# A change to a kernel

A Trainium2 kernel in raw Bass. Each change is traced through the code before it is run; then its result is given, and at the end why.

## The inputs

From the reference program:

~~~python
kernel_name = 'mk_gnn_ffn_d1_gnn_r8_6fe119'
~~~

The reference program's inputs, by name, type and shape:

~~~text
x: float32 [6250, 256]
src: int32 [200000]
dst: int32 [200000]
edge_attr_2: float32 [200000, 2]
L0_gnn_W_forward: float32 [64, 256]
L0_gnn_W_reverse: float32 [64, 256]
L0_gnn_attn_forward: float32 [1, 4, 64]
L0_ffn_gate_w: float32 [256, 16]
L0_ffn_gate_b: float32 [16]
L0_ffn_w1: float32 [16, 256, 512]
L0_ffn_b1: float32 [16, 512]
L0_ffn_w2: float32 [16, 512, 256]
L0_ffn_b2: float32 [16, 256]
L0_ffn_gamma: float32 [256]
L0_ffn_beta: float32 [256]
~~~

## The kernel

This version passes the check below. Parts that the changes do not touch are left out, as marked.

~~~python
from contextlib import ExitStack
import concourse.bass as bass
from concourse import mybir
F32 = mybir.dt.float32
BF16 = mybir.dt.bfloat16
I32 = mybir.dt.int32
U32 = mybir.dt.uint32
ALU = mybir.AluOpType
ACT = mybir.ActivationFunctionType
AX = mybir.AxisListType
ds = bass.ds
P = 128
# ... lines 13 to 16 left out
NT = -(-N // P)
# ... lines 18 to 22 left out
PARTS = [0, 3] + list(range(6, NT, 6)) + [NT]
NPART = len(PARTS) - 1
assert all(p % TRIPLE == 0 for p in PARTS[:-1])
MOST = max(b - a for a, b in zip(PARTS, PARTS[1:]))
assert NG * U == NT and NG % 2 == 1
EDGES = 200000
K = 8
CHUNK = K * P
RING = 4
EARLY = 3
NCH = -(-EDGES // (CHUNK * RING)) * RING
NIT = NCH // RING
# ... lines 35 to 40 left out
HOT = 3
NF = HOT * (NIT - 1)
# ... lines 43 to 47 left out
LEAD = 2
EXTRA = 8192
assert HOT <= EARLY < RING and NF % 3 == 0 and HALF <= NT - 2 * GP and KU * HEADS * W <= 512
MAXWIN = NP // W
MSG = HD + 1
COLS = HD + HEADS
ROW = 2 * COLS
# ... lines 55 to 63 left out
NJ = (2 * N + E * (P - 1)) // P + 1
# ... lines 65 to 73 left out
def after(eng, sem, count):
    if isinstance(count, int) and count <= 0:
        return
    eng.wait_ge(sem, count)
def settle(eng, turns):
    eng.sem_inc(turns, 1)
# ... lines 80 to 84 left out
def groups(eng, step):
    step(0)
    with eng.Fori(1, NG - 1) as i:
        step(i)
    step(NG - 1)
def alternate(eng, step):
    step(0, 0, 0)
    step(1, 1, 0)
    with eng.Fori(1, NG // 2) as k:
# ... lines 94 to 96 left out
def unrolled(eng, step):
    for i in range(NG):
        step(i, i % 2, i // 2)
def build(nc, x, src, src_hot, src_hot_t, dst, attr, w_fwd, w_rev, w_fwd_t, w_rev_t, attn_t, gate_w, gate_b,
          w1, b1, w2, b2, gamma, beta, out):
    table = nc.dram_tensor("node_table", (NP, ROW), F32).ap()
    keys = nc.dram_tensor("hot_keys", (HOT + NF, P), F32).ap()
    dispatched = nc.dram_tensor("dispatched", (SLOTS, XROW), F32).ap()
# ... lines 105 to 158 left out
def stage_edges(nc, tensors, g):
    block = g["block"]
    x, src, dst, attr, table, dispatched = (g[n] for n in ("x", "src", "dst", "attr", "table", "dispatched"))
    ident, ones, eps, iota_w, token_rows, acc, run_max, neg_shift = (
        g[n] for n in ("ident", "ones", "eps", "iota_w", "token_rows", "acc", "run_max", "neg_shift"))
    with ExitStack() as edges:
        esb, _, esem = tensors(edges)
        attr_all = esb("attr_all", [P, 2, NCH * K])
# ... lines 167 to 169 left out
        before = esb("before", [1, NCH], I32)
        behind = esb("behind", [P, NU])
        third = esb("third", [P, 3, NF])
        key = esb("key", [P, HOT, P])
        group_first = esb("group_first", [P, GP])
        key_ready = esem("keys_loaded")
        early_rows = esem("early_rows_gathered")
        s_x, hot_rows, keys = (g[n] for n in ("s_x", "hot_rows", "keys"))
        over_x = token_rows[:, :, :].rearrange("p t d -> p (t d)").bitcast(BF16)
        parts = over_x[:, 0:NT * 3 * ROW].rearrange("p (t m r) -> p t m r", t=NT, m=3)
        onehot = over_x[:, NT * 3 * ROW:NT * 3 * ROW + 2 * GP * P].rearrange("p (v g e) -> p v g e", v=2, g=GP)
        assert NT * 3 * ROW + 2 * GP * P <= 2 * NT * D and 3 * ROW * 2 <= D * 4
        index = esb("index", [P, RING, K], I32)
        rows = esb("rows", [P, RING, K, ROW])
        index_ready = [esem(f"index_ready{s}") for s in range(RING)]
        gathered = [esem(f"gathered{s}") for s in range(RING)]
        prepared = esem("edges_prepared")
        def gather(pool, s, ks, done):
            for k in ks:
                pool.indirect_dma_start(out=rows[:, s, k, :], out_offset=None, in_=table,
                                        in_offset=bass.IndirectOffsetOnAxis(ap=index[:, s, k:k + 1], axis=0))\
                    .then_inc(done, 16)
        with ExitStack() as ctx:
            sb, ps, sem = tensors(ctx)
            dst_i = dst_rel[:, :].bitcast(I32)
            attn_sb = sb("attn_sb", [HD, HEADS])
            w_all = sb("w_all", [P, KC, ROW])
            stats = sb("stats", [P, 2, MOST, 6])
            mv = sb("mv", [P, 3, MOST, 2])
            rstd = sb("rstd", [P, 4, MOST])
            lohi = sb("lohi", [P, 2, NU])
            x_tr = lohi[:, :, :].rearrange("p m n -> p (m n)")[:, 0:3 * 2 * D]\
                .rearrange("p (v w c n) -> p v w c n", v=3, w=2, c=KC)
            tab = rows[:, 0:EARLY, :, :].rearrange("p s k r -> p (s k r)")[:, 0:4 * MOST * ROW]\
                .rearrange("p (v u r) -> p v u r", v=4, u=MOST)
            spare = attr_all[:, :, :].rearrange("p d c -> p (d c)")
# ... lines 206 to 212 stand in the diff
            lohi_c = sb("lohi_c", [P, 2, 7])
            row = [lohi[0:1, 0, :], lohi[0:1, 1, :], behind[0:1, :]]
            chunk = rows[:, EARLY:RING, :, :].rearrange("p s k r -> p (s k r)")[0:1, 0:5 * NCH]\
                .rearrange("p (m c) -> p m c", m=5)
            span = before
            small = sb("small", [1, 16])
            p_xt = ps("p_xt", [P, 3, 512])
            p_tab = ps("p_tab", [P, 3, 512])
            p_a = ps("p_a", [P, 512])
            p_b = ps("p_b", [P, 512])
            p_c = p_xt[:, 2, :]
            p_d = p_tab[:, 2, :]
            s_edge = sem("destinations_and_edge_weights_loaded")
            s_w = sem("weights_loaded")
            s_ident = sem("ident_ready")
            s_chain = sem("dve_steps")
            s_eps = sem("eps_ready")
            s_bn = sem("stats_ready")
            s_mv = sem("mean_var_ready")
            s_sd = sem("deviation_ready")
            s_rstd = sem("rstd_ready")
            s_xt = sem("x_transposed")
            s_xtc = sem("x_t_copied")
            s_tab = sem("table_tile_done")
            s_tabc = [sem("table_tiles_copied_act"), sem("table_tiles_copied_dve")]
            s_max = sem("table_max_taken")
            s_stored = [sem(f"table_stored{v}") for v in range(4)]
            s_part = sem("table_parts_act")
            s_wp = sem("weight_steps_pe")
            s_wd = sem("weight_steps_dve")
            s_mp = sem("ranges_and_maxima_moved")
            s_lohi = sem("range_steps")
            s_ten = sem("maxima_columns")
            s_tenc = sem("maxima_reduced")
            s_shift = sem("shift_value")
            s_init = sem("pool_steps")
            s_hot = sem("one_hot_sources_moved")
            part_of = [max(i for i in range(NPART) if PARTS[i] <= t) for t in range(NT)]
            pairs = -(-NT // 2)
            triples = -(-NT // TRIPLE)
            def pair(q):
                return range(2 * q, min(2 * q + 2, NT))
            def triple(j):
                return range(TRIPLE * j, min(TRIPLE * j + TRIPLE, NT))
            def by_act(j):
                return j % 3 == 2
            def copied(n):
# ... lines 260 to 266 stand in the diff
                    act_steps += 1
                    high_at[i] = act_steps
# ... lines 269 to 282 stand in the diff
            @block.sync
            def _(sp):
                def load(i):
                    sp.dma_start(token_rows[:, PARTS[i]:PARTS[i + 1], 0:D], rows_of(x, i)).then_inc(s_x[i % 4], 16)
                for d, (nat, tr) in enumerate(((g["w_fwd"], g["w_fwd_t"]), (g["w_rev"], g["w_rev_t"]))):
                    sp.dma_start(w_nat[:, d, :], nat).then_inc(s_w, 16)
                    sp.dma_start(w_all[:, :, d * COLS:d * COLS + HD],
                                 tr.rearrange("(c p) f -> p c f", p=P)).then_inc(s_w, 16)
                sp.dma_start(attn_sb[:, :], g["attn_t"]).then_inc(s_w, 16)
                for i in range(NPART):
                    after(sp, s_x[i % 4], 16 * (i // 4))
                    load(i)
                    if i == 1:
                        sp.dma_start(hot_key[0:NF // 3, :, :].bitcast(I32),
                                     g["src_hot"].rearrange("(a b) p -> a b p", b=3)).then_inc(s_hot, 16)
                        sp.dma_start(third[:, 0, :].bitcast(I32), g["src_hot_t"]).then_inc(s_hot, 16)
                sp.dma_start(dst_i[:, :], dst).then_inc(s_edge, 16)
                for s in range(RING):
                    sp.dma_start(index[:, s, :], src[s]).then_inc(index_ready[s], 16)
                for i in range(NPART):
                    for copies, n in copied_part(i):
# ... lines 304 to 315 stand in the diff
                pool.wait_ge(s_init, 1)
                pool.affine_select(out=ident[:, :], in_=ident[:, :], compare_op=ALU.not_equal, fill=1.0,
                                   base=0, pattern=[[-1, P]], channel_multiplier=1).then_inc(s_ident, 1)
                pool.memset(ones[:, :], 1.0).then_inc(s_ident, 1)
                pool.iota(iota_w[:, :], pattern=[[1, W]], base=0, channel_multiplier=0,
                          allow_small_or_imprecise_dtypes=True).then_inc(s_ident, 1)
                pool.iota(group_first[:, :], pattern=[[P, GP]], base=0, channel_multiplier=1,
                          allow_small_or_imprecise_dtypes=True).then_inc(s_ident, 1)
                pool.memset(acc[:, 1:HEADS, :], 0.0).then_inc(s_init, 1)
                pool.wait_ge(s_hot, 32)
                source = hot_key[0:NF // 3, :, :]
                late = [hot_late[0:NF // 3, m, :, :] for m in range(2)]
                pool.tensor_copy(source, source.bitcast(I32)).then_inc(s_init, 1)
                pool.tensor_copy(third[:, 0, :], third[:, 0, :].bitcast(I32)).then_inc(s_init, 1)
                pool.wait_ge(s_init, 4)
                for m in range(2):
                    pool.tensor_scalar(late[m], source, float((m + 1) * GP * P), float(GP * P), ALU.is_ge, ALU.mult)\
                        .then_inc(s_init, 1)
                for m in range(2):
                    pool.tensor_scalar(third[:, m + 1, :], third[:, 0, :], float((m + 1) * GP * P), None, ALU.is_ge)\
                        .then_inc(s_init, 1)
                pool.wait_ge(s_init, 8)
                pool.tensor_tensor(source, source, late[0], ALU.subtract).then_inc(s_init, 1)
                pool.tensor_scalar(third[:, 0, :], third[:, 1, :], -1.0, 1.0, ALU.mult, ALU.add).then_inc(s_init, 1)
                pool.wait_ge(s_init, 10)
                pool.tensor_tensor(source, source, late[1], ALU.subtract).then_inc(s_init, 1)
                pool.tensor_tensor(third[:, 1, :], third[:, 1, :], third[:, 2, :], ALU.subtract).then_inc(s_init, 1)
                def part_of_parts(i, m):
# ... lines 344 to 365 stand in the diff
                    gather(pool, s, [KG], early_rows)
                for s in range(EARLY):
                    pool.wait_ge(index_ready[s], 16)
                    gather(pool, s, range(KG if s < HOT else K), gathered[s])
            @block.scalar
            def _(act):
                def copy(q):
                    n = len(pair(q))
                    act.wait_ge(s_xt, q + 1)
                    if q >= 3:
                        act.wait_ge(s_tab, (2 * q - 5) // TRIPLE + 1)
                    act.activation(x_tr[:, q % 3, 0:n, :, :].rearrange("p w c n -> p (w c n)"),
                                   p_xt[:, q % 3, 0:n * D], ACT.Copy).then_inc(s_xtc, 1)
                def table_copy(j):
                    i = part_of[TRIPLE * j]
                    act.wait_ge(s_tab, j + 1)
# ... lines 382 to 389 stand in the diff
                        last = act.activation(tab[:, i % 4, u, :], p_tab[:, j % 3, m * ROW:(m + 1) * ROW], ACT.Copy,
                                              scale=rstd[:, i % 4, u:u + 1])
                    last.then_inc(s_tabc[0], 1)
                def deviation(i):
                    n = PARTS[i + 1] - PARTS[i]
                    act.wait_ge(s_mv, i + 1)
                    if i >= 4:
                        for copies, m in copied_part(i - 4):
                            act.wait_ge(copies, m)
                    act.activation(rstd[:, i % 4, 0:n], mv[:, i % 3, 0:n, 1], ACT.Sqrt, bias=eps[:, 0:1])\
                       .then_inc(s_sd, 1)
                def high(i):
                    for copies, n in copied_part(i):
                        act.wait_ge(copies, n)
# ... lines 404 to 412 stand in the diff
                for q in range(pairs):
                    copy(q)
                    if q < 2:
                        deviation(q)
                        deviated = q + 1
                    while given < triples and -(-(TRIPLE * given + 1) // 2) + 2 <= q:
                        table_copy(given)
                        given += 3
                    if q >= 2 and deviated < NPART and 2 * q >= PARTS[deviated - 1]:
                        deviation(deviated)
                        deviated += 1
                    if kept < NPART and 2 * q >= PARTS[kept + 1] + 6:
                        high(kept)
                        if kept >= 2:
                            middle(kept - 2)
                        kept += 1
                while deviated < NPART:
                    deviation(deviated)
                    deviated += 1
                while given < triples:
                    table_copy(given)
                    given += 3
                for i in range(kept, NPART + 2):
                    if i < NPART:
                        high(i)
                    if i >= 2:
                        middle(i - 2)
            @block.tensor
            def _(pe):
                pe.wait_ge(s_ident, 1)
# ... lines 443 to 449 left out
                last.then_inc(s_wp, 1)
# ... lines 451 to 459 left out
                def product(t):
# ... lines 461 to 467 left out
                    for c in range(KC):
                        last = pe.matmul(p_tab[:, j % 3, m * ROW:(m + 1) * ROW], x_tr[:, q % 3, t % 2, c, :],
# ... lines 470 to 475 left out
                for c in range(KC):
                    last = pe.matmul(p_b[:, 0:ROW], ones[:, :], w_all[:, c, :], start=(c == 0), stop=(c == KC - 1))
                last.then_inc(s_wp, 1)
# ... lines 479 to 515 left out
            def _(dve):
# ... lines 517 to 525 left out
                dve.wait_ge(s_wp, 1)
                for d in range(2):
                    last = dve.tensor_copy(w_all[:, :, d * COLS + HD:(d + 1) * COLS],
                                           p_a[:, 2 * d * HEADS:2 * (d + 1) * HEADS]
                                           .rearrange("p (c h) -> p c h", c=KC))
                last.then_inc(s_wd, 1)
                link(dve.memset(stats[:, :, :, :], 0.0))
                dve.wait_ge(s_wp, 2)
                dve.scalar_tensor_tensor(out=w_all[:, :, :], in0=p_b[:, 0:ROW].unsqueeze(1)
                                         .broadcast_to([P, KC, ROW]), scalar=-1.0 / D, in1=w_all[:, :, :],
                                         op0=ALU.mult, op1=ALU.add).then_inc(s_wd, 1)
                by_unit = dst_rel[:, :].rearrange("p (c k) -> p c k", k=KU)
                def statistics(i, first, last):
                    dve.wait_ge(s_x[i % 4], 16 * (i // 4 + 1))
                    if first == 0:
                        after(dve, s_mv, i - 1)
                    for u in range(first, last):
                        dve.bn_stats(stats[:, i % 2, u, :], token_rows[:, PARTS[i] + u, :]).then_inc(s_bn, 1)
                def aggregate(i):
                    n = PARTS[i + 1] - PARTS[i]
                    dve.wait_ge(s_bn, PARTS[i + 1])
                    after(dve, s_sd, i - 2)
                    for u in range(n):
                        last = dve.bn_aggr(mv[:, i % 3, u, :], stats[:, i % 2, u, :])
                    last.then_inc(s_mv, 1)
                def inverse(i):
                    n = PARTS[i + 1] - PARTS[i]
                    dve.wait_ge(s_sd, i + 1)
                    dve.reciprocal(rstd[:, i % 4, 0:n], rstd[:, i % 4, 0:n]).then_inc(s_rstd, 1)
                def table_copy(j):
                    i, n = part_of[TRIPLE * j], len(triple(j))
                    u = TRIPLE * j - PARTS[i]
                    dve.wait_ge(s_tab, j + 1)
# ... lines 559 to 566 stand in the diff
                       .then_inc(s_tabc[1], 1)
                def largest(i):
# ... lines 569 to 579 stand in the diff
                    statistics(i, 0, PARTS[i + 1] - PARTS[i])
                    aggregate(i)
                inverse(0)
                for i in range(NPART):
                    mine = [j for j in range(PARTS[i] // TRIPLE, -(-PARTS[i + 1] // TRIPLE)) if not by_act(j)]
                    coming = PARTS[i + 3] - PARTS[i + 2] if i + 2 < NPART else 0
                    half = coming // 2
                    if coming:
                        statistics(i + 2, 0, half)
                    if mine:
                        table_copy(mine[0])
                    if i + 1 < NPART:
                        inverse(i + 1)
                    if coming:
                        statistics(i + 2, half, coming)
                        aggregate(i + 2)
                    for j in mine[1:]:
# ... lines 597 to 604 stand in the diff
                link(dve.tensor_copy(dst_rel[:, :], dst_i[:, :]))
                dve.tensor_reduce(lohi[:, 0, :], by_unit, AX.X, ALU.min).then_inc(s_lohi, 1)
                dve.tensor_reduce(lohi[:, 1, :], by_unit, AX.X, ALU.max).then_inc(s_lohi, 1)
                dve.wait_ge(s_edge, 32)
                for d in range(2):
                    dve.tensor_reduce(ten[:, 8 + d:9 + d], attr_all[:, d, :], AX.X, ALU.max,
                                      apply_absolute_value=True).then_inc(s_ten, 1)
                dve.wait_ge(s_mp, 1)
                for m, (of, op) in enumerate(((p_xt, ALU.min), (p_tab, ALU.max))):
                    dve.tensor_reduce(lohi_c[0:UB, m, :], of[0:UB, :, :].rearrange("p a (b q) -> p (a b) q", q=P)
                                      [:, 0:7, :], AX.X, op).then_inc(s_lohi, 1)
                dve.wait_ge(s_mp, 2)
                dve.tensor_reduce(ten_max[:, :], p_d[0:10, 0:P], AX.X, ALU.max).then_inc(s_tenc, 1)
                dve.wait_ge(s_mp, 3)
                for m, of in enumerate((p_xt, p_tab)):
                    dve.tensor_copy(row[m][:, 0:4 * UB], of[0:1, 0, 0:4 * UB])
                    dve.tensor_copy(row[m][:, 4 * UB:NU], of[0:1, 1, 0:3 * UB]).then_inc(s_lohi, 1)
                dve.wait_ge(s_lohi, 6)
                by_chunk = [row[m].rearrange("p (c u) -> p c u", u=UPC) for m in range(3)]
                base, most, widest, count, until = (chunk[:, m, :] for m in range(5))
                dve.tensor_copy(firsts[:, :], row[0])
                dve.tensor_reduce(base, by_chunk[0], AX.X, ALU.min)
                link(dve.tensor_reduce(most, by_chunk[1], AX.X, ALU.max))
                link(dve.tensor_tensor(by_chunk[2], by_chunk[0], base.unsqueeze(2).broadcast_to([1, NCH, UPC]),
                                       ALU.subtract))
                dve.sem_inc(s_lohi, 1)
                link(dve.tensor_tensor(row[1], row[1], row[0], ALU.subtract))
                link(dve.tensor_reduce(widest, by_chunk[1], AX.X, ALU.max))
                link(dve.tensor_scalar(widest, widest, float(W), None, ALU.is_ge))
                link(dve.tensor_tensor(most, most, base, ALU.subtract))
# ... lines 635 to 641 left out
                link(dve.tensor_tensor(until, until, count, ALU.subtract))
# ... lines 643 to 647 left out
                for h, (lo_b, behind_b) in enumerate(((p_a, p_c), (p_b, p_tab[:, 1, :]))):
                    half = slice(h * (NU // 2), (h + 1) * (NU // 2))
                    dve.tensor_tensor(by_unit[:, half, :], by_unit[:, half, :],
                                      lo_b[:, 0:NU // 2].unsqueeze(2).broadcast_to([P, NU // 2, KU]),
                                      ALU.subtract)
# ... lines 653 to 662 left out
                dve.wait_ge(s_init, 2)
                dve.tensor_copy(neg_shift[:, :], p_d[:, 2 * P:2 * P + 1]).then_inc(prepared, 1)
        with ExitStack() as ctx:
# ... lines 666 to 710 left out
            def chunks(eng, begin, step, begun=0):
# ... lines 712 to 714 left out
                with eng.Fori(1, NIT - 1) as it:
# ... lines 716 to 723 left out
            def arrived(c, s, it):
                return 16 * (K * it + (K_LAST if final(c) else K) if s >= HOT else KG * (it + 1))
            def all_rows(eng, c, s, it):
                eng.wait_ge(gathered[s], arrived(c, s, it))
                if s < HOT and isinstance(it, int) and it == 0:
                    eng.wait_ge(early_rows, 16 * HOT)
                elif s < HOT:
                    eng.wait_ge(hot_kept, 2 * (fill_of(s, it) + 1))
            def fill_of(s, it):
                return (it - 1) * HOT + s
            def coming(s, it, ahead):
                t, jt = (s + ahead) % RING, it + (s + ahead) // RING
                if t >= HOT or isinstance(jt, int) and not 0 < jt < NIT:
                    return None
                return fill_of(t, jt), t, jt
            def last_in_place(f, s):
                return f - (1, 3, 2)[s]
            def load(eng, ap, most):
                return nc.values_load_multi_w_load_instructions(
                    ap, engines=[eng.engine], min_val=0, max_val=most)[1]
# ... lines 744 to 752 left out
            def _(sp):
                def step(c, s, it, _):
                    after(sp, gathered[s], 16 * (K if s >= HOT else KG) * it)
                    if s < HOT:
                        sp.wait_ge(early_rows, 16 * HOT)
                    sp.dma_start(index[:, s, :], src[c] if isinstance(c, int)
                                 else src[ds(c, 1)].rearrange("a p k -> (a p) k")).then_inc(index_ready[s], 16)
                    if s == 1:
                        sp.wait_ge(hot_built, 2 * HOT * it)
                        sp.dma_start(key[:, :, :], keys[ds(it * HOT, HOT), :].partition_broadcast(P))\
# ... lines 763 to 765 left out
            def _(pool):
                def step(c, s, it, _):
# ... lines 768 to 771 left out
                    gather(pool, s, range(KG if s < HOT else K_LAST if final(c) else K), gathered[s])
                pool.wait_ge(prepared, 1)
                chunks(pool, lambda it: None, step, EARLY)
            @block.scalar
            def _(act):
                def step(c, s, it, _):
                    v = s % 2
                    after(act, rows_used, c)
                    act.activation(attr_p, attr_all[:, :, ds(c * K, K)], ACT.Copy)\
                       .then_inc(attr_ready, 1)
                    all_rows(act, c, s, it)
                    after(act, msg_ready, c - 1)
                    for k in range(K):
                        last = act.activation(p_part[:, v, k, :], rows[:, s, k, COLS:COLS + HD], ACT.Copy,
                                              scale=attr_all[:, 1, ds(c * K + k, 1)])
                    last.then_inc(rev_part, 1)
                    act.wait_ge(score_ready, c + 1)
                    after(act, val_ready, c)
                    act.activation(ex_p, score[:, v, :, :], ACT.Exp, bias=neg_shift[:, 0:1])\
                       .then_inc(exp_ready, 1)
                    if coming(s, it, 1):
                        keep_first(c + 1, *coming(s, it, 1))
                def keep_first(c, f, s, it):
                    act.wait_ge(hot_rows, f + 1)
                    after(act, rows_used, c - RING + 1)
                    act.activation(rows[:, s, KG, :], p_hot[:, s % 2, 0:ROW], ACT.Copy, scale=third[:, 0, ds(f, 1)])\
                       .then_inc(hot_third, 1)
                act.wait_ge(prepared, 1)
                act.wait_ge(s_init, 12)
                chunks(act, lambda it: None, step)
            @block.tensor
            def _(pe):
# ... lines 804 to 809 stand in the diff
                    sum_units(pe, p_win[:, :], hot_ex[:, :, :, :], UPC).then_inc(summed, 1)
                    with pe.If(loaded[s] > EXTRA - 1):
                        ahead, = load(pe, before[:, ds(c, 1)], NCH * (MAXWIN + 1))
                        with pe.Fori(0, loaded[s] >> 13) as j:
# ... lines 814 to 821 stand in the diff
                    for gr in ORDER:
                        if gr in (0, ORDER[HALF]):
                            pe.wait_ge(hot_built, 2 * (HOT + f) + 1 + (gr > 0))
                        width = len(range(gr, NT, GP))
                        for m in range(3):
                            last = pe.matmul(p_hot[:, s % 2, 0:width * ROW], onehot[:, s % 2, gr, :],
                                             parts[:, gr:NT:GP, m, :], start=(gr == 0 and m == 0),
                                             stop=(gr == ORDER[-1] and m == 2))
                    last.then_inc(hot_rows, 1)
                pe.wait_ge(s_init, parts_done)
                chunks(pe, begin, step)
            @block.vector
            def _(dve):
                def begin(it):
                    return load(dve, extras[:, ds(it * RING, RING)], EXTRA * (MAXWIN + 2))
                def first_of(word):
                    return nc.s_assert_within(word & (EXTRA - 1), 0, NP - 1)
                def add_window(psum, node):
                    to = acc[:, :, ds(node, W)]
# ... lines 841 to 846 stand in the diff
                    dve.tensor_tensor(part[:, :, :], rows[:, s, :, 0:COLS],
                                      attr_p[:, 0, :].unsqueeze(2).broadcast_to([P, K, COLS]), ALU.mult)\
                       .then_inc(fwd_part, 1)
                    dve.tensor_tensor(rev_p, rows[:, s, :, COLS + HD:ROW],
                                      attr_p[:, 1, :].unsqueeze(2).broadcast_to([P, K, HEADS]), ALU.mult)\
                       .then_inc(rows_used, 1)
                    if isinstance(c, int) and c == 0:
                        dve.wait_ge(s_iota, 1)
                    after(dve, val_ready, c)
                    dve.tensor_tensor(hot[:, :, :],
                                      dst_rel[:, ds(c * K, K)].unsqueeze(2).broadcast_to([P, K, W]),
                                      iota_p.unsqueeze(1).broadcast_to([P, K, W]), ALU.is_equal)\
                       .then_inc(hot_ready, 1)
                    dve.wait_ge(fwd_part, c + 1)
                    dve.wait_ge(rows_used, c + 1)
                    dve.tensor_tensor(raw[:, :, :], part[:, :, HD:COLS], rev_p, ALU.add).then_inc(raw_ready, 1)
                    dve.wait_ge(raw_ready, c + 1)
                    dve.scalar_tensor_tensor(out=score[:, v, :, :], in0=raw[:, :, :], scalar=0.2, in1=raw[:, :, :],
                                             op0=ALU.mult, op1=ALU.max).then_inc(score_ready, 1)
                    if not isinstance(c, int) or c > 0:
                        finish(c - 1, (s - 1) % RING)
                    dve.wait_ge(score_ready, c + 1)
                    after(dve, max_taken, c)
                    real = K_LAST if final(c) else K
                    dve.tensor_tensor(run_max[:, 0:real, :], run_max[:, 0:real, :], score[:, v, 0:real, :], ALU.max)\
                       .then_inc(max_taken, 1)
                    dve.wait_ge(rev_part, c + 1)
                    after(dve, summed, c)
                    dve.tensor_tensor(msg[:, :, 0:HD], part[:, :, 0:HD], p_part[:, v, :, :], ALU.add)\
                       .then_inc(msg_ready, 1)
                    dve.wait_ge(hot_ready, c + 1)
                    dve.wait_ge(exp_ready, c + 1)
                    dve.tensor_tensor(
                        hot_ex[:, :, :, :],
                        hot[:, :, :].unsqueeze(2).broadcast_to([P, K, HEADS, W]),
# ... lines 882 to 889 stand in the diff
                    dve.wait_ge(key_ready, 16 * it)
                    if not (isinstance(it, int) and it == 1 and s < 2):
                        dve.wait_ge(hot_rows, last_in_place(f, s) + 1)
                    for a, b in ((0, HALF), (HALF, GP)):
                        dve.tensor_tensor(onehot[:, s % 2, a:b, :],
                                          key[:, s, :].unsqueeze(1).broadcast_to([P, b - a, P]),
                                          group_p[:, a:b].unsqueeze(2).broadcast_to([P, b - a, P]), ALU.is_equal)\
                           .then_inc(hot_built, 1)
                def keep_others(f, s, it):
                    dve.wait_ge(hot_third, f + 1)
                    row = rows[:, s, KG, :]
                    for m in range(1, 3):
                        after(dve, hot_kept, 2 * f + m - 1)
                        dve.scalar_tensor_tensor(out=row, in0=p_hot[:, s % 2, m * ROW:(m + 1) * ROW],
                                                 scalar=third[:, m, ds(f, 1)], in1=row, op0=ALU.mult, op1=ALU.add)\
                           .then_inc(hot_kept, 1)
                def finish(c, s):
                    words = load(dve, firsts[:, ds(c * UPC, UPC)], NP - 1)
                    dve.wait_ge(summed, c + 1)
                    for u in range(UPC):
                        after(dve, added, c * UPC + u)
                        add_window(p_win[0:MSG, u * HEADS * W:(u + 1) * HEADS * W], words[u])\
                            .then_inc(added, 1)
                def extra_windows(c, s, word):
                    with dve.If(word > EXTRA - 1):
                        ahead, = load(dve, before[:, ds(c, 1)], NCH * (MAXWIN + 1))
                        here = dst_rel[:, ds(c * K, K)]
                        dve.tensor_scalar(rel_x[:, :], here, float(W), FAR, ALU.is_lt, ALU.mult)
                        dve.tensor_copy(iota_x[:, :], iota_w[:, :])
                        dve.drain()
# ... lines 920 to 943 left out
                dve.sem_inc(hot_built, 2 * HOT)
# ... lines 945 to 948 left out
                dve.wait_ge(s_init, 12)
                chunks(dve, begin, step)
                finish(NCH - 1, RING - 1)
def stage_nodes(nc, tensors, g):
# ... lines 953 to 963 left out
    with ExitStack() as ctx:
# ... lines 965 to 994 left out
        spare = sb("spare", [P, E * NT + (2 + E) * NJ])
        many = spare[:, 0:E * NT].rearrange("p (e t) -> p e t", e=E)
        start, row_f = (spare[:, E * NT + m * NJ:E * NT + (m + 1) * NJ] for m in range(2))
        ntile = sb("ntile", [P, E])
        ends = sb("ends", [P, E])
        cmp = spare[:, E * NT + 2 * NJ:E * NT + (2 + E) * NJ].rearrange("p (j e) -> p j e", e=E)
# ... lines 1001 to 1048 left out
        def reloaded(i):
            return g["s_x"][(NPART + i) % 4], 16 * ((NPART + i) // 4 + 1)
        @block.sync
        def _(sp):
            sp.dma_start(gate_w_sb[:, :, :], g["gate_w"].rearrange("(c p) e -> p c e", p=P)).then_inc(s_in, 16)
            sp.dma_start(gate_b_sb[:, :], g["gate_b"].partition_broadcast(P)).then_inc(s_in, 16)
            sp.wait_ge(g["hot_rows"], NF)
# ... lines 1056 to 1105 left out
        def _(act):
            act.wait_ge(s_top, 1)
            act.activation(eps4[:, :], top4[:, :], ACT.Exp, bias=neg_shift[0:HEADS, 0:1]).then_inc(s_eps, 1)
            def stage(i, a, b):
                for u in range(a, b):
                    t = i * U + u
                    after(act, s_gt, t - reuse(u, GB, U) + 1)
                    act.activation(staged[:, u % GB, :, :], acc[:, :, ds(t * P, P)], ACT.Copy).then_inc(s_st, 1)
            def totals(i):
                act.wait_ge(s_pre, i + 1)
                after(act, s_slot, STEPS * i)
                act.activation(total[:, :, 1:1 + G], p_n[:, 1, 0:E * G].rearrange("p (e g) -> p e g", g=G),
                               ACT.Copy).then_inc(s_tot, 1)
            def transposed(i):
                for u in range(U):
# ... lines 1121 to 1123 left out
                    act.activation(xt[:, u % 2, :, :],
                                   p_t[:, u % 2, 0:D].rearrange("p (c n) -> p c n", c=KC), ACT.Copy)\
# ... lines 1126 to 1220 left out
        def _(dve):
# ... lines 1222 to 1284 left out
            def best_two(i, v, k):
# ... lines 1286 to 1315 left out
                dve.tensor_tensor(xn[:, v, :, D + 2], best[:, :, 1], best[:, :, 0], ALU.subtract)
# ... lines 1317 to 1355 left out
            link(dve.tensor_tensor(region[:, :], total[:, :, 0], region[:, :], ALU.subtract))
# ... lines 1357 to 1366 left out
            link(dve.tensor_tensor(start[:, :], iota_j[:, :], start[:, :], ALU.subtract))
# ... lines 1368 to 1380 left out
def stage_experts(nc, tensors, g):
# ... lines 1382 to 1387 left out
    with ExitStack() as ctx:
# ... lines 1389 to 1426 left out
        def turns_of(eng, step):
            more, = nc.values_load_multi_w_load_instructions(more_turns[:, :], engines=[eng.engine],
# ... lines 1429 to 1431 left out
            with eng.Fori(1, more + 1) as i:
# ... lines 1433 to 1440 left out
        def load(eng, of, i, first, n, most=E - 1):
            return nc.values_load_multi_w_load_instructions(
                of[:, ds(i * R5 + first, n)], engines=[eng.engine], min_val=0, max_val=most)[1]
# ... lines 1444 to 1513 left out
        def _(act):
            def rows_t(j, u):
                act.wait_ge(s_t, j + 1)
                after(act, s_h, j - 1)
                act.activation(xt[:, u, :, :], p_x[:, u, 0:D].rearrange("p (c n) -> p c n", c=KC), ACT.Copy)\
# ... lines 1519 to 1539 left out
            def own_row(j, r):
                act.wait_ge(s_first, j + 1)
                after(act, s_ys, j - 1)
                act.activation(own[:, r % 2, :], xs[:, r, 0:D], ACT.Copy, scale=is_first[:, r:r + 1])\
# ... lines 1544 to 1593 left out
        def _(dve):
# ... lines 1595 to 1601 left out
            def front(j, r, i, e):
# ... lines 1603 to 1614 left out
                dve.scalar_tensor_tensor(out=change[:, r:r + 1], in0=odds[:, r:r + 1], scalar=1.0,
                                         in1=second[:, r:r + 1], op0=ALU.subtract, op1=ALU.mult)\
# ... lines 1617 to 1631 left out
            def step(j, r, i, last):
                if behind(r, last, 1):
                    e, = load(dve, expert_of_tile, i, r, 1)
                else:
                    e, coming = load(dve, expert_of_tile, i, r, 2)
                    front(j + 1, (r + 1) % R5, i + (r + 1) // R5, coming)
# ... lines 1638 to 1642 left out
    with ExitStack() as ctx:
# ... lines 1644 to 1713 left out
        def _(act):
            def second_rows(n):
                act.wait_ge(s_y0[n % LOADED], loaded(n))
                for m, t in enumerate(tiles[n][on_pool[n]:]):
                    z = first_sum[n] + m
                    after(act, s_zd, z - SUMS + 1)
                    act.activation(p_y1[:, z % SUMS, 0:D], y1[:, n % LOADED, t - spots[n], :], ACT.Copy)\
# ... lines 1721 to 1816 left out
def kernel(**inputs):
# ... lines 1818 to 1824 left out
    attr = np.pad(a["edge_attr_2"], ((0, pad), (0, 0)), mode="edge").reshape(NCH, K, P, 2).transpose(2, 3, 0, 1)
    arrays = {
        "x": np.pad(a["x"], ((0, NP - N), (0, 0))),
        "src": src,
        "src_hot": src.reshape(NIT, RING, P, K)[1:, 0:HOT, :, K - 1].reshape(NF, P),
        "src_hot_t": src.reshape(NIT, RING, P, K)[1:, 0:HOT, :, K - 1].reshape(NF, P).T,
        "dst": dst.reshape(P, NCH * K),
        "attr": attr.reshape(P, 2, NCH * K),
# ... lines 1833 to 1857 left out
~~~

## The check

Each version is built for the chip and then run in the instruction-level simulator with its race detector on. The run must end, and the outputs must be finite and agree with the reference within bounds. A version can fail by a data race, a semaphore race, a deadlock, NaN or inf, wrong values, a read of memory that it has not written, or a refusal by the build. The simulator fills memory that was never written with NaN and refuses most reads of bytes that still belong to an earlier tile. The race detector takes semaphore waits and drains, with what follows from them, as order. Queue order serves between TensorE's matmuls and transposes, except in the row-tile case below; on another engine it does not order a compute instruction's write after an earlier compute instruction's read, whatever the distance. It also counts as data races, when nothing orders them, two engines on one PSUM bank and 32-partition quadrant, reads included; two matmuls from different row tiles of one tiling mode into one bank and quadrant; and two Pool instructions in which different Q7 cores both read or both write the same 16 partitions, the cores being counted from each operand's start partition. A wait on an engine's compute instruction covers its earlier compute instructions. Most reads of SBUF or PSUM bytes last written under another tensor's name are refused, padding included.

## Change 1, to the kernel above

~~~diff
--- before.py
+++ after.py
@@ -206,7 +206,6 @@
             hot_key = spare[:, 0:3 * P].rearrange("p (b e) -> p b e", b=3)
             hot_late = spare[:, 3 * P:9 * P].rearrange("p (m b e) -> p m b e", m=2, b=3)
             w_nat = spare[0:HD, 9 * P:9 * P + 2 * D].rearrange("p (d n) -> p d n", d=2)
-            rest = spare[:, 9 * P:9 * P + 2 * MOST * ROW].rearrange("p (v u r) -> p v u r", v=2, u=MOST)
             tab_max = sb("tab_max", [P, 2, HEADS])
             ten = sb("ten", [P, 10])
             ten_max = sb("ten_max", [10, 1])
@@ -260,7 +259,17 @@
                 return (s_tabc[0], n // 3), (s_tabc[1], n - n // 3)
             def copied_part(i):
                 return copied(-(-PARTS[i + 1] // TRIPLE))
-            high_at, mid_at, rest_at, low_at = {}, {}, {}, {}
+            high_at, mid_at, low_at = {}, {}, {}
+            score_at, largest_at, rest_at, max_steps = {}, {}, {}, 0
+            for i in range(NPART + 1):
+                if i:
+                    score_at[i - 1], largest_at[i - 1] = max_steps + 1, max_steps + 2
+                    max_steps += 2
+                if i >= 2:
+                    max_steps += 1
+                    rest_at[i - 2] = max_steps
+            max_steps += 1
+            rest_at[NPART - 1] = max_steps
             act_steps, pool_steps = 0, 12
             for i in range(NPART + 2):
                 if i < NPART:
@@ -269,14 +278,18 @@
                 if i >= 2:
                     act_steps += 1
                     mid_at[i - 2] = act_steps
-            for i in range(NPART + 1):
-                if i < NPART:
-                    pool_steps += 1
-                    rest_at[i] = pool_steps
-                if i >= 1:
-                    pool_steps += 1
-                    low_at[i - 1] = pool_steps
+            for i in range(NPART):
+                pool_steps += 1
+                low_at[i] = pool_steps
             parts_done = pool_steps
+            def rest_of(i):
+                return tab[:, i % 4, 0:PARTS[i + 1] - PARTS[i], :]
+            def take_high(eng, i):
+                eng.wait_ge(s_stored[i % 4], 16 * (i // 4 + 1))
+                eng.wait_ge(s_part, high_at[i])
+                eng.wait_ge(s_max, largest_at[i])
+                eng.tensor_tensor(rest_of(i), rest_of(i), parts[:, PARTS[i]:PARTS[i + 1], 0, :], ALU.subtract)\
+                   .then_inc(s_max, 1)
             def rows_of(dram, i):
                 a, b = PARTS[i], PARTS[i + 1]
                 return dram[a * P:b * P, :].rearrange("(u p) d -> p u d", p=P)
@@ -304,12 +317,15 @@
                         sp.wait_ge(copies, n)
                     sp.dma_start(rows_of(table, i), tab[:, i % 4, 0:PARTS[i + 1] - PARTS[i], :])\
                       .then_inc(s_stored[i % 4], 16)
-                sp.wait_ge(s_init, 12)
-                sp.dma_start(keys[HOT:HOT + NF, :].rearrange("(a b) p -> a b p", b=3), hot_key[0:NF // 3, :, :]).then_inc(s_hot, 16)
-                sp.wait_ge(s_hot, 48)
-                sp.wait_ge(s_init, parts_done)
-                sp.wait_ge(s_edge, 16)
-                sp.dma_start(attr_all[:, :, :], attr).then_inc(s_edge, 16)
+                    if i == 2:
+                        sp.wait_ge(s_init, 12)
+                        sp.dma_start(keys[HOT:HOT + NF, :].rearrange("(a b) p -> a b p", b=3),
+                                     hot_key[0:NF // 3, :, :]).then_inc(s_hot, 16)
+                    if i == 3:
+                        sp.wait_ge(s_hot, 48)
+                        sp.wait_ge(s_wp, 1)
+                        sp.wait_ge(s_edge, 16)
+                        sp.dma_start(attr_all[:, :, :], attr).then_inc(s_edge, 16)
             @block.gpsimd
             def _(pool):
                 pool.memset(ident[:, :], 0.0).then_inc(s_init, 1)
@@ -344,22 +360,16 @@
                     return parts[:, PARTS[i]:PARTS[i + 1], m, :]
                 def low(i):
                     pool.wait_ge(s_part, mid_at[i])
-                    pool.wait_ge(s_init, rest_at[i])
-                    pool.tensor_tensor(part_of_parts(i, 2), rest[:, i % 2, 0:PARTS[i + 1] - PARTS[i], :],
-                                       part_of_parts(i, 1), ALU.subtract).then_inc(s_init, 1)
+                    pool.wait_ge(s_max, rest_at[i])
+                    pool.tensor_tensor(part_of_parts(i, 2), rest_of(i), part_of_parts(i, 1), ALU.subtract)\
+                        .then_inc(s_init, 1)
                 for i in range(NPART):
-                    n = PARTS[i + 1] - PARTS[i]
-                    pool.wait_ge(s_part, high_at[i])
-                    if i >= 2:
-                        pool.wait_ge(s_init, low_at[i - 2])
-                    pool.tensor_tensor(rest[:, i % 2, 0:n, :], tab[:, i % 4, 0:n, :], part_of_parts(i, 0),
-                                       ALU.subtract).then_inc(s_init, 1)
-                    if i >= 1:
-                        low(i - 1)
-                low(NPART - 1)
+                    if i == NPART - 1:
+                        take_high(pool, i)
+                    low(i)
                 for v in range(4):
                     pool.wait_ge(s_stored[v], 16 * ((NPART + 3 - v) // 4))
-                pool.wait_ge(s_max, 2 * NPART)
+                pool.wait_ge(s_max, max_steps)
                 pool.wait_ge(s_init, parts_done)
                 for s in range(HOT):
                     pool.wait_ge(index_ready[s], 16)
@@ -382,8 +392,8 @@
                     act.wait_ge(s_rstd, i + 1)
                     if i >= 4:
                         act.wait_ge(s_stored[i % 4], 16 * (i // 4))
-                        act.wait_ge(s_max, 2 * (i - 3))
-                        act.wait_ge(s_init, rest_at[i - 4])
+                        act.wait_ge(s_max, rest_at[i - 4])
+                        act.wait_ge(s_init, low_at[i - 4])
                     for t in triple(j):
                         u = t - PARTS[i]
                         m = t % TRIPLE
@@ -404,9 +414,8 @@
                     act.activation(parts[:, PARTS[i]:PARTS[i + 1], 0, :], tab[:, i % 4, 0:PARTS[i + 1] - PARTS[i], :],
                                    ACT.Copy).then_inc(s_part, 1)
                 def middle(i):
-                    act.wait_ge(s_init, rest_at[i])
-                    act.activation(parts[:, PARTS[i]:PARTS[i + 1], 1, :], rest[:, i % 2, 0:PARTS[i + 1] - PARTS[i], :],
-                                   ACT.Copy).then_inc(s_part, 1)
+                    act.wait_ge(s_max, rest_at[i])
+                    act.activation(parts[:, PARTS[i]:PARTS[i + 1], 1, :], rest_of(i), ACT.Copy).then_inc(s_part, 1)
                 act.wait_ge(s_eps, 1)
                 act.activation(ten_max[:, :], eps[0:10, :], ACT.Sqrt, bias=eps[0:10, 0:1])
                 deviated, given, kept = 0, 2, 0
@@ -559,8 +568,8 @@
                     dve.wait_ge(s_rstd, i + 1)
                     if i >= 4:
                         dve.wait_ge(s_stored[i % 4], 16 * (i // 4))
-                        dve.wait_ge(s_max, 2 * (i - 3))
-                        dve.wait_ge(s_init, rest_at[i - 4])
+                        dve.wait_ge(s_max, rest_at[i - 4])
+                        dve.wait_ge(s_init, low_at[i - 4])
                     dve.tensor_tensor(tab[:, i % 4, u:u + n, :],
                                       p_tab[:, j % 3, 0:n * ROW].rearrange("p (u r) -> p u r", r=ROW),
                                       rstd[:, i % 4, u:u + n].unsqueeze(2).broadcast_to([P, n, ROW]), ALU.mult)\
@@ -569,11 +578,11 @@
                     n = PARTS[i + 1] - PARTS[i]
                     for copies, m in copied_part(i):
                         dve.wait_ge(copies, m)
-                    after(dve, s_max, 2 * i)
+                    after(dve, s_max, score_at[i] - 1)
                     scores = tab[:, i % 4, 0:n, :].rearrange("p u (d c) -> p d c u", d=2)[:, :, HD:COLS, :]
                     dve.tensor_reduce(ten[:, 0:8].rearrange("p (d h) -> p d h", d=2), scores, AX.X, ALU.max,
                                       apply_absolute_value=True).then_inc(s_max, 1)
-                    dve.wait_ge(s_max, 2 * i + 1)
+                    dve.wait_ge(s_max, score_at[i])
                     dve.tensor_tensor(tab_max[:, :, :], tab_max[:, :, :],
                                       ten[:, 0:8].rearrange("p (d h) -> p d h", d=2), ALU.max).then_inc(s_max, 1)
                 for i in range(2):
@@ -597,8 +606,11 @@
                         table_copy(j)
                     if i:
                         largest(i - 1)
+                    if i >= 2:
+                        take_high(dve, i - 2)
                 largest(NPART - 1)
-                dve.wait_ge(s_max, 2 * NPART)
+                take_high(dve, NPART - 2)
+                dve.wait_ge(s_max, largest_at[NPART - 1])
                 dve.tensor_copy(ten[:, 0:8], tab_max[:, :, :].rearrange("p d h -> p (d h)")).then_inc(s_ten, 1)
                 dve.wait_ge(s_tab, triples)
                 dve.wait_ge(s_edge, 16)
@@ -804,6 +816,8 @@
                 def begin(it):
                     return load(pe, extras[:, ds(it * RING, RING)], EXTRA * (MAXWIN + 2))
                 def step(c, s, it, loaded):
+                    if coming(s, it, LEAD):
+                        fetch(*coming(s, it, LEAD))
                     pe.wait_ge(msg_ready, c + 1)
                     pe.wait_ge(val_ready, c + 1)
                     after(pe, added, UPC * c)
@@ -814,8 +828,6 @@
                             pe.wait_ge(x_hot, ahead + j + 1)
                             sum_units(pe, p_x, hot_ex_x[:, :, :, :], 1).then_inc(x_summed, 1)
                         pe.nop()
-                    if coming(s, it, LEAD):
-                        fetch(*coming(s, it, LEAD))
                 def fetch(f, s, it):
                     if not (isinstance(it, int) and it == 1 and s < 2):
                         pe.wait_ge(hot_kept, 2 * (last_in_place(f, s) + 1))
@@ -841,6 +853,8 @@
                     return dve.tensor_tensor(to, to, psum.rearrange("p (h w) -> p h w", h=HEADS), ALU.add)
                 def step(c, s, it, loaded):
                     v = s % 2
+                    if coming(s, it, LEAD):
+                        build_hot(*coming(s, it, LEAD))
                     all_rows(dve, c, s, it)
                     dve.wait_ge(attr_ready, c + 1)
                     after(dve, msg_ready, c)
@@ -882,8 +896,6 @@
                         ex_p.unsqueeze(3).broadcast_to([P, K, HEADS, W]), ALU.mult)\
                        .then_inc(val_ready, 1)
                     extra_windows(c, s, loaded[s])
-                    if coming(s, it, LEAD):
-                        build_hot(*coming(s, it, LEAD))
                     if coming(s, it, 1):
                         keep_others(*coming(s, it, 1))
                 def build_hot(f, s, it):
~~~

### Trace

1. Hunks in order.
- H1: `rest` (a view of `spare`, that is of `attr_all`) is removed.
- H2: new counts `score_at`, `largest_at`, `rest_at`, `max_steps` on `s_max`.
- H3: `low_at` recounted on `s_init`; `take_high` subtracts in place on `tab`, increments `s_max`.
- H4: SP stores `keys` at i==2, loads `attr_all` at i==3; waits `s_init` 12, `s_hot` 48, `s_wp` 1, `s_edge` 16.
- H5: Pool `low` reads `tab`; Pool runs `take_high(NPART-1)`; final wait `max_steps`.
- H6, H8: `table_copy` waits on ACT and DVE.
- H7: `middle` reads `tab`, waits `s_max`.
- H9, H10: `largest` waits; DVE `take_high(i-2)`, then `take_high(NPART-2)`.
- H11 to H14: `fetch` (PE) and `build_hot` (DVE) move to the head of `step`; `p_hot`, `onehot`, `hot_built`, `hot_rows`, `hot_kept`, `key_ready`.

2. Counts on `s_max`. Loop i=1: score[0]=1, largest[0]=2. i=2: score[1]=3, largest[1]=4, rest[0]=5. i=3: 6, 7, rest[1]=8. With L=NPART, i=L gives score[L-1]=3L-3, largest[L-1]=3L-2, rest[L-2]=3L-1; then rest[L-1]=3L=max_steps. DVE issues `largest(i-1)`, `take_high(i-2)`, and after the loop `largest(L-1)`, `take_high(L-2)`: the same order, 3L-1 increments. The last belongs to Pool.

3. Is Pool's increment ordered after DVE's rest[L-2]? `take_high(pool, L-1)` waits only on largest[L-1]=3L-2, but Pool has run `low(L-2)` first, with `pool.wait_ge(s_max, rest_at[i])` = 3L-1. At that wait Pool has given nothing, so DVE's increments alone meet it. ACT's `middle(L-2)` waits 3L-1; Pool's `low(L-2)` waits `mid_at[L-2]`, so that ACT wait also precedes Pool's increment. DVE's `wait_ge(s_max, largest_at[NPART - 1])` at 3L-2 is met by DVE's own increments, since Pool's follows 3L-1. The counts are unambiguous.

4. In-place subtract on `tab`. Earlier readers of slot i%4: the SP store (`s_stored` 16*(i//4+1)), `high(i)` (`s_part` high_at[i]), `largest(i)` (`s_max`). All three are waited for. Later readers `middle` and `low` wait rest_at[i]. Refill for part i waits stored, rest_at[i-4], and low_at[i-4], which follows `mid_at`. The gathers into `rows` wait `max_steps` and `parts_done`=12+L. The `ten` copy after the loop waits 3L-2, covering `largest`'s read.

5. Can ACT reach `middle(i-4)` before a table copy that needs `low(i-4)`? TRIPLE is left out; the assert with PARTS=[0,3,6,12,18,24,...] and the name give 3. ACT copies triples j=2,5,8,...; `table_copy(given)` runs when ceil((3j+1)/2)+2 <= q. `high(kept)` runs when 2q >= PARTS[kept+1]+6: high0 q=5, high1 q=6, high2 with middle0 q=9, high3 with middle1 q=12, high4 with middle2 q=15, high5 with middle3 q=18. Triple 8 is tile 24, part 5, needs low(1), at q=15; middle1 was at q=12. Triple 11 is tile 33, part 6, needs low(2), q=19; middle2 at 15. Triple 14, tile 42, part 8, needs low(4), q=24; part k starts at 6(k-1), high(k) at q=3k+3, middle4 with high6 at q=21. ACT's own order holds.

6. Cross-engine cycle with DVE. DVE trip i copies part i first (needs low(i-4), so middle(i-4), at ACT q=3(i-2)+3=3i-3, with high(i-2)). Before it ACT needs `copy(q)` up to 3i-3, which waits `s_tab` (2q-5)//3+1 = (6i-11)//3+1 = 2i-3 triples, j<=2i-4; part i starts at triple 2i-2. PE reuses `p_tab` j%3, so j=2i-4 needs copy of 2i-7, an earlier part. ACT's deviations: deviation(d) at 2q >= PARTS[d-1]=6(d-2), so at q=3i-3 d=i+1, needing `s_mv` i+2, `aggregate(i+1)`, done in DVE trip i-1. middle(i-4) needs take_high(i-4), trip i-2. DVE `take_high(i-2)` in trip i needs high(i-2), already passed. ACT triple copies by q=3i-3: (3j+1)/2+2<=3i-3 gives j<=2i-4, part i-1, needing rstd(i-1), trip i-2. No cycle here. SP's added waits (`s_init` 12, `s_wp` 1) do not depend on later stores.

7. Early `attr_all` load. It overwrites `hot_key`, `hot_late`, `w_nat`. Pool's uses end at `s_init` 12, waited at i==2; the keys store is covered by `s_hot` 48. The readers of `w_nat` are in left-out lines 443 to 449, ending in `last.then_inc(s_wp, 1)`; `s_wp` 1 covers them on PE. All `s_init` increments come from Pool's compute instructions in order, so the wait for 12 is unambiguous. `s_edge` 16 is waited before the second DMA. `w_nat` now overlaps no `rest` write.

8. PE `fetch` moved. LEAD=2: step s fetches slot t=(s+2)%4 if t<3. s=0: t=2, jt=it, f=3(it-1)+2. s=2: t=0, jt=it+1, f=3it. s=3: t=1, f=3it+1. It waits `hot_kept` 2*(last_in_place+1). t=0: f-1=3(it-1)+2, slot 2 of trip it, kept by `keep_others` at the end of DVE step s=1 (coming ahead 1), after ACT's `keep_first` in step 1. DVE step 1 needs `summed` c=1's predecessor only; step 2's `finish(c-1)` needs PE step 1. t=2: f-2, slot 0 of trip it, kept in step 3 of trip it-1. t=1: f-3, long done. None waits on the step being entered.

9. DVE `build_hot` at head. It waits `hot_rows` last_in_place+1: for s=2, fill 3(it-1)+2, fetched at PE step 0; for s=0, fill 3(it-1), fetched at PE step 2 of the previous trip. Both lie earlier. `onehot[:, s%2]` and `p_hot[:, s%2]` reuse keep their waits. PE fetch needs `hot_built`, given at the head of the same DVE step.

10. `key_ready`. `build_hot(f,t,jt)` waits 16*jt. At DVE step s=2 of trip it, jt=it+1, needing keys loaded by SP at its step s==1, `keys[ds(it*HOT,HOT)]`. With `keys[HOT:]` holding fill 0, SP trip it loads keys for jt=it, so SP's step c=4jt+1 is needed. It waits `gathered[1]` >= 16*KG*jt, the gathers of trips 0..jt-1, i.e. chunk 4(jt-1)+1, already consumed by DVE step 1 of trip jt-1; also SP step 4jt waits gathers of chunk 4(jt-1), and step 4(jt-1)+3 waits earlier ones. `hot_built` >= 6*jt: initial 6 plus 2 per build; fills up to 3(jt-1)-1 give 6+6(jt-1)=6jt, the last built at DVE step 0 of trip jt-1. All precede step 2 of trip jt-1. SP's loop range is left out.

11. First trip. `build_hot` at c=2 reads `key`, `group_p`, writes `onehot` over `token_rows`. `group_p`'s writer is left out (lines 945 to 948 or 666 to 710). Steps 0 and 1 still precede it, with the `s_iota` wait at c==0; coming(0,0,2) has jt=0 and is None. PE waits `s_init` parts_done before reading `parts`. `parts` overlays `token_rows`: the writes keep the same producers; `low` follows `middle`, later than before.

12. Legality. Pool `take_high` has fp32 `tab` in and out with bf16 `parts`, all SBUF, start partition 0; `low` reads after waiting 3L, which orders the Q7 cores. Consecutive `low(i)` touch different columns with the same core mapping. PSUM: `fetch` into `p_hot` now runs beside DVE's `finish` on `p_win`; their allocation is left out, and `hot_kept` closes `p_hot` readers of the same half. Values: the residual is the same fp32 difference.

13. Weighing. No certain fault was found. The riskiest new accesses are Pool's shared increment on `s_max`, closed by `low(NPART-2)`'s wait on rest_at, and the early `attr_all` load, closed by `sp.wait_ge(s_wp, 1)` and `s_hot` 48. The forecast is a pass.

Verdict before the run: it passes the check (chance of passing: 66 in 100).

### Result

The version passed the check. It also gave the right result on a Trainium2 chip.

## Why change 1 passed

A near version failed with a data race:

~~~text
RaceCondition: Single-core race (core 0)
READ(tab_max) without proper synchronization with prior op WRITE(tab_max) which is DVE instruction #156, but this READ is only synchronized with DVE instructions through #155.
Prior Instruction I-1179 : DVE TensorTensor wait:S[table_max_taken]>=27 out=[dt.float32@tab_max_set:[[8, 128], [1, 8]]] in=[dt.float32@tab_max_set:[[8, 128], [1, 8]], dt.float32@ten_set:[[10, 128], [1, 8]]] op=AluOpType.max  update:S[table_max_taken]++1
Current Instruction I-1185 : DVE TensorCopy wait:S[table_max_taken]>=20 out=[dt.float32@ten_set:[[10, 128], [1, 8]]] in=[dt.float32@tab_max_set:[[8, 128], [1, 8]]]  update:S[maxima_columns]++1
~~~

From that version to this one:

~~~diff
--- before.py
+++ after.py
@@ -611,5 +611,5 @@
                 largest(NPART - 1)
                 take_high(dve, NPART - 2)
-                dve.wait_ge(s_max, 2 * NPART)
+                dve.wait_ge(s_max, largest_at[NPART - 1])
                 dve.tensor_copy(ten[:, 0:8], tab_max[:, :, :].rearrange("p d h -> p (d h)")).then_inc(s_ten, 1)
                 dve.wait_ge(s_tab, triples)
~~~

The fragile place is the recount of `s_max`. Once `take_high` increments it too, every old constant on it is stale. The near run's wait of 20 is `2 * NPART`, so NPART is 10. That gives `score_at[9]` = 27, `largest_at[9]` = 28, `rest_at[8]` = 29 and `max_steps` = 30.

I-1179, the last update of `tab_max` in `largest`, waits for 27 and makes the count 28. I-1185, the copy `dve.tensor_copy(ten[:, 0:8], tab_max...)`, reads `tab_max`. In the original kernel 20 was that final update, because each part gave two increments. In the near version 20 is `rest_at[5]`, passed long before. The `take_high(dve, NPART - 2)` in between waits on `s_max` only for `largest_at[8]` = 25. The newest order is the wait for 27, matching "through #155".

`dve.wait_ge(s_max, largest_at[NPART - 1])` waits for 28 and names the write itself.

The deciding rule comes from the message: a DVE read after a DVE write needs a wait that covers the writer or an explicit drain between them. The Trainium skill, "VectorE: DVE Perf Modes", agrees that such a read can be stale. It also reports that one intervening DVE op removed the staleness it measured, and `take_high` intervenes here, so the page and the message disagree on this pair. The near version on a chip: not run.

The trace in hindsight. The forecast was right. Steps 2 to 4 decided it, and their counts hold at NPART = 10: 27, 28, 29, 30. Step 4 found the wait for 28 but credited it only with `largest`'s read of `ten`; the access the near run flagged is the read of `tab_max`.

Step 6, "needs high(i-2), already passed", holds through `table_copy`'s wait on `low_at[i - 4]` only from trip 4. In trip 2 the `s_part` wait inside `take_high` supplies the order.

Steps 5, 6, 7, 10, 11 and 12 rested on left-out lines: `TRIPLE`, PE's `p_tab` waits, the `w_nat` readers, SP's loop range, `group_p`, PSUM placement. The pass settles those doubts for the inputs checked.

To carry over. When a change adds increments to a shared semaphore, recount every wait on it, including the single waits after the loop, and confirm that each value still covers the earlier reads and writes that the wait guards, even on the same engine.
